# A change to a kernel

A Trainium2 kernel in raw Bass. Each change is traced through the code before it is run; then its result is given, and at the end why.

## The inputs

The reference program's inputs, by name, type and shape:

~~~text
x: float32 [3125, 256]
src: int32 [103125]
dst: int32 [103125]
L0_gnn_Wq: float32 [256, 256]
L0_gnn_Wk: float32 [256, 256]
L0_gnn_Wv: float32 [256, 256]
L0_gnn_ln_g: float32 [256]
L0_gnn_ln_b: float32 [256]
L0_gnn_W1: float32 [256, 1024]
L0_gnn_b1: float32 [1024]
L0_gnn_alpha: float32 [1024]
L0_gnn_W2: float32 [1024, 256]
L0_gnn_b2: float32 [256]
L0_mix_Wqkv: float32 [768, 256]
L0_mix_bqkv: float32 [768]
L0_mix_Wproj: float32 [256, 256]
L0_mix_bproj: float32 [256]
L0_mix_temperature: float32 [1, 8, 1, 1]
L0_ffn_Wr: float32 [256, 8]
L0_ffn_br: float32 [8]
L0_ffn_ln_g: float32 [8, 256]
L0_ffn_ln_b: float32 [8, 256]
L0_ffn_W1: float32 [8, 256, 1024]
L0_ffn_b1: float32 [8, 1024]
L0_ffn_W2: float32 [8, 1024, 256]
L0_ffn_b2: float32 [8, 256]
~~~

## The kernel

This version passes the check below. Parts that the changes do not touch are left out, as marked.

~~~python
from contextlib import ExitStack
import numpy as np
import concourse.bass as bass
from concourse import mybir
F32 = mybir.dt.float32
BF16 = mybir.dt.bfloat16
I32 = mybir.dt.int32
ALU = mybir.AluOpType
ACT = mybir.ActivationFunctionType
AX = mybir.AxisListType
ds = bass.ds
N = 3125
F = 256
FC = F // 128
TP = 125
NT = N // TP
U = 5
HG = 4
DG = F // HG
HM = 8
DM = F // HM
# ... lines 22 to 33 left out
L = 8
NB = -(-EDGES // L)
# ... lines 36 to 43 left out
RING = 4
DROP = -1e30
COEF_MICRO = 9 * (NT + 1)
KEEP = 3
Q_MICRO = COEF_MICRO + KEEP + 2
HW = HM // 2 * V1
# ... lines 50 to 56 stand in the diff
BIG = 1e30
EPS = 1e-5
SCALE = float(DM) ** 0.25
MIX_BLOCKS = ((2, 3, 4), (5, 0, 1))
PAD_DST = 4000
# ... lines 62 to 64 left out
class Order:
    def __init__(self, eng, sem, base=0):
        self.eng, self.sem, self.base, self.n = eng, sem, base, 0
    def __call__(self, ins):
        ins.then_inc(self.sem, 1)
        self.n += 1
        self.eng.wait_ge(self.sem, self.base + self.n)
def bcast(ap, *shape):
    return ap.broadcast_to(list(shape))
def over_tiles(eng, body, n=NT, unroll=U):
# ... lines 75 to 82 left out
def within(x, count):
    return not isinstance(x, int) or x < count
def wait(eng, sem, value):
    if not isinstance(value, int) or value > 0:
        eng.wait_ge(sem, value)
def psum_turn(u, j):
    return u if j == 0 else u - 1
class Memory:
# ... lines 91 to 97 left out
        for sem in self.held:
            self.nc.gpsimd.sem_clear(sem)
            self.nc.release_semaphore(sem)
    def sb(self, name, shape, dt=F32):
        return self.stack.enter_context(self.nc.sbuf_tensor(name, list(shape), dt))
    def ps(self, name, shape, dt=F32):
        return self.stack.enter_context(self.nc.psum_tensor(name, list(shape), dt))
    def sem(self, name):
        self.held.append(self.nc.alloc_semaphore(name))
        return self.held[-1]
    def gather_sems(self, name, n):
        return [self.nc.alloc_semaphore(f"{name}{i}") for i in range(n)]
    def sems(self, name, n):
        return [self.sem(f"{name}{i}") for i in range(n)]
# ... lines 112 to 122 left out
def stage_project(nc, a, t, m):
    mean, rstd = m.sb("mean", [TP, NT]), m.sb("rstd", [TP, NT])
    wqkv = m.sb("wqkv", [128, FC, 3 * F])
    with Memory(nc) as s:
# ... lines 127 to 131 left out
        x_in, w_in, c_in = s.sems("x_in", U), s.sem("w_in"), s.sem("c_in")
        turned, drained, stats_done = s.sem("turned"), s.sem("drained"), s.sem("stats_done0")
# ... lines 134 to 137 left out
        def _(sp):
            sp.dma_start(t.ident[:, :], a["c_ident"]).then_inc(c_in, 16)
            sp.dma_start(t.identb[:, :], a["c_identb"]).then_inc(c_in, 16)
            sp.dma_start(wst[:, :, :], a["L0_mix_Wqkv"].rearrange("(o p) f -> p o f", p=128)).then_inc(w_in, 16)
            sp.dma_start(wpst[:, :, :], a["L0_mix_Wproj"].rearrange("(o p) f -> p o f", p=128)).then_inc(w_in, 16)
            sp.dma_start(t.late_bias[:, 0:2 * F], a["L0_mix_bqkv"][F:3 * F].partition_broadcast(TP)).then_inc(w_in, 16)
            sp.dma_start(t.late_bias[:, 2 * F:3 * F], a["L0_mix_bqkv"][0:F].partition_broadcast(TP)).then_inc(w_in, 16)
            for i, name in enumerate(("L0_gnn_Wk", "L0_gnn_Wv", "L0_gnn_Wq")):
                sp.dma_start(wqkv[:, :, i * F:(i + 1) * F], a[name].rearrange("(k p) n -> p k n", p=128)).then_inc(w_in, 16)
            sp.dma_start(t.iota[:, :], a["c_iota"][0, 0:128].partition_broadcast(128)).then_inc(c_in, 16)
            sp.dma_start(t.pcol[:, :], a["c_unused"]).then_inc(c_in, 16)
            sp.wait_ge(w_in, 7 * 16)
            sp.wait_ge(c_in, 4 * 16)
        @block.scalar
        def _(act):
            for part in range(U):
                at = slice(part * U, (part + 1) * U)
                for rows in (slice(0, WIDE), slice(WIDE, TP)):
                    act.dma_start(t.x_all[rows, at, :], a["x"].rearrange("(t p) f -> p t f", p=TP)[rows, at, :]
                                  ).then_inc(x_in[part], 16)
# ... lines 158 to 160 left out
        def _(pe):
            pe.wait_ge(c_in, 4 * 16)
            pe.wait_ge(w_in, 7 * 16)
            for i, (what, b, c) in enumerate(banks):
                if i >= 4:
                    pe.wait_ge(drained, i - 3)
                if what == "mix":
                    for j, o in enumerate(MIX_BLOCKS[c]):
                        last = pe.transpose(tp[i % 4][:, j * 128:(j + 1) * 128],
                                            wst[:, o, b * 128:(b + 1) * 128], t.ident[:, :])
                else:
                    for j in range(2):
                        last = pe.transpose(tp[i % 4][:, j * 128:(j + 1) * 128],
                                            wpst[:, j, b * 128:(b + 1) * 128], t.ident[:, :])
                last.then_inc(turned, 1)
        @block.vector
        def _(dve):
            order = Order(dve, dve_order)
            def drain(i):
                what, b, c = banks[i]
                dve.wait_ge(turned, i + 1)
# ... lines 182 to 186 left out
            for part in range(U):
                dve.wait_ge(x_in[part], 2 * 16)
                for u in range(part * U, (part + 1) * U):
                    dve.bn_stats(st[:, u, :], t.x_all[:, u, :]).then_inc(stats_done, 1)
# ... lines 191 to 199 left out
    with Memory(nc) as s:
        R = 3
# ... lines 202 to 214 left out
        rows = s.sb("b_rows", [1, 3, TILES])
        count, count_w = s.sb("count", [1, N_STEPS]), s.sb("count_w", [NT, N_STEPS])
        win_end, win_id = s.sb("win_end", [NT, 1]), s.sb("win_id", [NT, 1])
        before, last_tile = s.sb("before", [NT, TILES]), s.sb("last_tile", [NT, 3])
        passed = s.sb("passed", [NT, N_STEPS])
        step_row = s.sb("step_row", [1, 2, N_STEPS])
        turn_ps = [s.ps(f"turn_ps{i}", [128, FC, TP]) for i in range(2)]
# ... lines 222 to 226 left out
        xn_ready, turned, xnT_ready, kv_made, kv_ready, q_made, q_ready = (
            s.sem("p_" + x) for x in ("xn", "turned", "xnT", "kv_made", "kv", "q_made", "q"))
        xn_out, kv_out, q_out = (s.sems(x, R) for x in ("xn_out", "kv_out", "q_out"))
# ... lines 230 to 234 left out
        def _(sp):
            full = EDGES // (NBP * L)
            for at, name, pad in zip(edges, ("src", "dst"), (1, 0)):
                for k in range(2):
                    first = k * L
                    left = EDGES - first - full * NBP * L
                    whole = a[name][first:first + full * NBP * L].rearrange("(p c) -> p c", c=NBP * L)
                    for rows in (slice(0, WIDE), slice(WIDE, full)):
                        sp.dma_start(at[k][rows, :], whole[rows, :]).then_inc(edge_in, 16)
# ... lines 244 to 372 left out
        def _(pe):
            def turn(u):
                pe.wait_ge(xn_ready, u + 1)
                wait(pe, xnT_ready, u - 1)
                for k in range(FC):
                    last = pe.transpose(turn_ps[u % 2][:, k, :], xn_t[u % R][0:TP, k * 128:(k + 1) * 128], t.ident[0:TP, 0:TP])
                last.then_inc(turned, 1)
# ... lines 380 to 404 left out
        self.arrived, self.src, self.grow, self.factor, self.turn_ps = arrived, src, grow, factor, turn_ps
# ... lines 406 to 476 left out
def stage_edges_and_mix(nc, a, t):
    x = t.mix
    with Memory(nc) as s:
        ring = t.ring
        blocks = [s.sb(f"blocks{i}", [128, T3W], BF16) for i in range(3)]
        q_win = [s.sb(f"q_win{i}", [128, F]) for i in range(3)]
        later = [s.sb(f"later{i}", [128, 128], BF16) for i in range(2)]
# ... lines 484 to 517 left out
        turn_ps = bank_t[0:3 * DM, :].bitcast(BF16).rearrange("p (h n) -> p h n", h=HM)
# ... lines 519 to 532 left out
        y_ps, norm_ps = ([b[:, at:at + FC * TP].rearrange("p (k n) -> p k n", k=FC) for b in y_banks] for at in (0, FC * TP))
# ... lines 534 to 537 left out
        compared, found, idx_ready, spread_ready, find_read, placed = (
            s.sem("e_" + n) for n in ("compared", "found", "idx", "spread", "find_read", "placed"))
        q_ready, q_read, reduced, scored, top_ready, less_ready, exp_ready, val_ready, act_val_ready, folded, folding, sum_ready, part_ready, carrier = (
            s.sem("e_" + n) for n in ("q", "q_read", "reduced", "scored", "top", "less", "exp", "val", "act_val", "folded", "folding", "sum", "part", "carrier"))
        level_split, level_in = s.sem("level_split"), s.sem("level_in")
        c_in, x_in, added, iotas = s.sem("mixc_in"), s.sems("q_x_in", 2), s.sem("added"), s.sem("iotas")
# ... lines 544 to 547 left out
        qT_ready, qf_ready, qphi_ready, y_summed, log_ready, inv_ready, y_ready, out_ready, biased_ready = (
# ... lines 549 to 556 left out
        def _(pool):
            for n in range(TILES):
# ... lines 559 to 562 left out
                for e in range(L):
                    pool.indirect_dma_start(out=ring[:, n % RING, e, :], out_offset=None, in_=t.kv_tab,
                                            in_offset=bass.IndirectOffsetOnAxis(ap=idx[n % 6][:, e:e + 1], axis=0)
                                            ).then_inc(landed[n % RING * 2 + e // (L // 2)], 16)
        @block.sync
        def _(sp):
            def load_blocks(n):
                wait(sp, found, n - 2)
                first = load_step(sp, t.first_block, n, NB - 1)
                sp.dma_start(blocks[n % 3][1:128, :], t.t3[ds(first, 127), :]).then_inc(blocks_in[n % 3], 16)
                sp.dma_start(blocks[n % 3][0:1, :], t.t3[ds(first + T3R, 1), :]).then_inc(blocks_in[n % 3], 16)
            def load_q(n):
                wait(sp, q_ready, n - 2)
                first = load_step(sp, t.first_node, n, N - 1)
# ... lines 577 to 605 left out
        def _(dve):
# ... lines 607 to 702 left out
            def coef(h):
# ... lines 704 to 718 left out
                elif h == HM + 1:
# ... lines 720 to 730 left out
                    last = x.slv_acc[0:1, 2, :, :].rearrange("p a (h e) -> p a h e", h=HM // 2)
# ... lines 732 to 845 left out
        def _(act):
# ... lines 847 to 851 left out
            def weigh_slot(n, e):
                act.wait_ge(exp_ready, n + 1)
                act.wait_ge(landed[n % RING * 2 + 1], 16 * (L // 2) * (n // RING + 1))
                for h in range(HG):
                    one = act.activation(val[n % 2][:, e, h, 0:DG], ring[:, n % RING, e, F + h * DG:F + (h + 1) * DG], ACT.Copy,
# ... lines 857 to 926 left out
        def _(pe):
# ... lines 928 to 961 left out
            def k_last(u, k):
                if u >= 0 and k > 0:
# ... lines 964 to 970 left out
                    last = u == NT - 1
# ... lines 972 to 1005 left out
            def turn(u):
                wait(pe, biased_ready, u - 1)
                for b in range(FC):
                    pe.transpose(qT_ps[:, b, :], q_.unit[u % 2][:, b * 128:(b + 1) * 128], t.ident[0:TP, 0:TP])
                q_.pe_turn(pe, u, t.identb).then_inc(q_.turned, 1)
# ... lines 1011 to 1084 left out
def stage_merge(nc, a, t):
# ... lines 1086 to 1089 left out
    with Memory(nc) as s:
# ... lines 1091 to 1094 left out
        run = s.sb("run", [TILES, HG, 128])
# ... lines 1096 to 1212 left out
        def _(dve):
# ... lines 1214 to 1260 left out
            for b in range(N_STEPS // RUN):
                _, window = nc.values_load_multi_w_load_instructions(t.step_w[0:1, b * RUN:(b + 1) * RUN], [mybir.EngineType.DVE],
                                                                     min_val=0, max_val=NT - 1)
# ... lines 1264 to 1285 left out
    f.w1 = spare[:, 8:10, :, :].rearrange("p s j f -> p (s j f)").rearrange("p (k n) -> p k n", k=FC)
    f.w2 = spare[:, 10:12, :, :].rearrange("p s j f -> p (s j) f")
    f.zeros = spare[:, 12:14, :, :].rearrange("p s j f -> p (s j f)")[:, 0:F]
    f.cols_in = m.sb("g_cols_in", [2 * HB, 128])
    f.gamma, f.beta, f.b2 = m.sb("gamma", [TP, F]), m.sb("beta", [TP, F]), m.sb("g_b2", [TP, F])
    f.wr, f.br = m.sb("wr", [128, FC, NEX]), m.sb("br", [TP, NEX])
    f.small_in, f.w_in, f.xn_in = m.sem("g_small_in"), m.sem("g_w_in"), m.sem("g_xn_in")
    f.zeros_ready, f.zero_out = m.sem("zeros_ready"), m.sem("zero_out")
    return f
def stage_graph_ffn(nc, a, t):
    with Memory(nc) as s:
        spare = t.ring[:, :, :, :].rearrange("p r s f -> p (r s f)").rearrange("p (s j f) -> p s j f", j=4, f=F)
        f = t.ffn
        w1, w2, cols_in, gamma, beta, b2, wr, br = f.w1, f.w2, f.cols_in, f.gamma, f.beta, f.b2, f.wr, f.br
# ... lines 1300 to 1318 left out
        y_ps, logit_ps = s.ps("gy_ps", [TP, F]), s.ps("logit_ps", [TP, NEX])
        cols_turned, cols_ready, carrier = s.sem("g_cols_turned"), s.sem("g_cols_ready"), s.sem("g_carrier")
# ... lines 1321 to 1325 left out
        r1_turned, r1T_ready, h_ready, biased, y_ready, z_turned, zT_ready, logit_ready = (
# ... lines 1327 to 1337 left out
        def _(dve):
# ... lines 1339 to 1342 left out
            def join(b, tile):
                u, j, _ = tile
                dve.wait_ge(counted[b], u + 1)
                dve.sem_inc(carrier, 1)
# ... lines 1347 to 1351 left out
            def body(at):
# ... lines 1353 to 1400 left out
                if after:
                    u, j, _ = after
                    dve.wait_ge(y_ready, u + 1)
                    dve.tensor_tensor(plus[:, :], y_ps[:, :], b2[:, :], ALU.add).then_inc(plus_ready, 1)
                if end:
                    u, j, _ = end
                    dve.wait_ge(fin_ready, u + 1)
                    dve.tensor_tensor(t.x_all[:, u, :], t.x_all[:, u, :], fin[:, :], ALU.add).then_inc(x_ready, 1)
# ... lines 1409 to 1427 left out
                if join_x:
                    u, j, _ = join_x
                    dve.wait_ge(x_ready, u + 1)
                    dve.sem_inc(carrier, 1)
                    dve.bn_stats(st[2][j][:, :], t.x_all[:, u, :]).then_inc(counted[2], 1)
                if residual:
                    u, j, i = residual
                    dve.wait_ge(weighted, u + 1)
                    dve.tensor_tensor(s0[j][:, :], branch[j][:, :], t.xn_all[:, u, :], ALU.add).then_inc(s0_ready, 1)
# ... lines 1437 to 1450 left out
            dve.tensor_copy(cols[:, :, :], z_ps[:, 0, 0:2 * HB].rearrange("p (c b) -> p c b", c=2)).then_inc(cols_ready, 1)
# ... lines 1452 to 1454 left out
        def _(act):
            act.preload_act_table(ACT.Sqrt)
            def root(b, tile):
                if tile:
                    u, j, _ = tile
                    act.wait_ge(var_ready[b], u + 1)
                    act.activation(std[b][j][:, :], mv[b][j][:, 1:2], ACT.Sqrt, bias=eps[:, :]).then_inc(std_ready[b], 1)
            def body(at):
                if at(-5):
                    u, j, _ = at(-5)
                    act.wait_ge(z_turned, u + 1)
                    act.activation(zT[:, :, :], z_ps[:, :, :], ACT.Copy).then_inc(zT_ready, 1)
                if at(1):
                    u, j, _ = at(1)
                    act.wait_ge(r1_turned, u + 1)
                    act.activation(r1T[:, :, :], r1_ps[:, :, :], ACT.Copy).then_inc(r1T_ready, 1)
                if at(4):
                    u, j, _ = at(4)
                    act.wait_ge(den_inv, u + 1)
                    for h in range(HG):
                        one = act.activation(branch[j][:, h * DG:(h + 1) * DG], t.acc[:, u, h * (DG + 1):h * (DG + 1) + DG], ACT.Copy,
                                             scale=den[j][:, 1, h:h + 1])
                    one.then_inc(weighted, 1)
                if at(1):
                    u, j, i = at(1)
                    act.wait_ge(h_ready, u + 1)
                    for b in range(HB):
                        one = act.activation(hid[j][:, b, :], hid_ps[j % 2][:, b // 4, (b % 4) * TP:(b % 4 + 1) * TP],
                                             ACT.Identity, bias=cols[:, 0, b:b + 1])
                    one.then_inc(biased, 1)
                root(3, at(-4))
                root(1, at(-1))
                root(2, at(-3))
                root(0, at(3))
            over_pipeline(act, body)
        @block.tensor
        def _(pe):
            pe.wait_ge(f.small_in, 6 * 16)
            pe.transpose(z_ps[:, 0, 0:2 * HB], cols_in[:, :], t.ident[0:2 * HB, 0:2 * HB]).then_inc(cols_turned, 1)
            pe.wait_ge(cols_ready, 1)
            pe.wait_ge(f.w_in, 3 * 16)
            def body(at):
                if at(-5):
                    u, j, _ = at(-5)
                    pe.wait_ge(z_ready, u + 1)
                    wait(pe, zT_ready, u)
                    for k in range(FC):
                        mm = pe.transpose(z_ps[:, k, :], z[j][:, k * 128:(k + 1) * 128], t.ident[0:TP, 0:TP])
                    mm.then_inc(z_turned, 1)
                if at(1):
                    u, j, _ = at(1)
                    pe.wait_ge(r1_ready, u + 1)
                    wait(pe, r1T_ready, u)
                    for k in range(FC):
                        mm = pe.transpose(r1_ps[:, k, :], r1[j][:, k * 128:(k + 1) * 128], t.ident[0:TP, 0:TP])
                    mm.then_inc(r1_turned, 1)
                if at(-5):
                    u, j, _ = at(-5)
                    pe.wait_ge(zT_ready, u + 1)
                    wait(pe, logit_read, u)
                    for k in range(FC):
                        mm = pe.matmul(logit_ps[:, :], zT[:, k, :], wr[:, k, :], start=(k == 0), stop=(k == FC - 1))
                    mm.then_inc(logit_ready, 1)
                if at(1):
                    u, j, _ = at(1)
                    pe.wait_ge(r1T_ready, u + 1)
                    wait(pe, biased, psum_turn(u, j))
                    for b in range(HB):
                        for k in range(FC):
                            mm = pe.matmul(hid_ps[j % 2][:, b // 4, (b % 4) * TP:(b % 4 + 1) * TP], w1[:, k, b * 128:(b + 1) * 128],
                                           r1T[:, k, :], start=(k == 0), stop=(k == FC - 1))
                    mm.then_inc(h_ready, 1)
                if at(0):
                    u, j, _ = at(0)
                    pe.wait_ge(act_ready, u + 1)
                    wait(pe, plus_ready, u)
                    for b in range(HB):
                        mm = pe.matmul(y_ps[:, :], hid[j][:, b, :], w2[:, b, :], start=(b == 0), stop=(b == HB - 1))
                    mm.then_inc(y_ready, 1)
            over_pipeline(pe, body)
# ... lines 1535 to 1559 stand in the diff
            tri = s.sb("tri", [TP, TP])
            tile_at = s.sb("tile_at", [1, NMT])
            tab_in = s.sb("tab_in", [NEX * HB + 2 * NEX * FC, 128])
            more, same = s.sb("more", [TP, NT, NEX, NEX]), s.sb("same", [TP, NT, NEX, NEX])
            rank = s.sb("rank", [TP, NT, NEX])
            pick = s.sb("pick", [TP, 3, NT, NEX])
            prod = s.sb("r_prod", [TP, 2, NT, NEX])
            best = s.sb("best", [TP, 2, NT])
            diff, p2, den = s.sb("diff", [TP, NT]), s.sb("p2", [TP, NT]), s.sb("r_den", [TP, NT])
            tot, upto, at = s.sb("tot", [TP, NEX, NT]), s.sb("upto", [TP, NEX, NT]), s.sb("at", [TP, NEX, NT])
            size, size_i = s.sb("size", [TP, 4, NEX]), s.sb("size_i", [TP, 2, NEX], I32)
            pos_f = s.sb("pos_f", [TP, 2, NT])
            past = s.sb("past", [1, NMT, NEX])
            tile_f = s.sb("tile_f", [1, 2, NMT])
            weight = s.sb("weight", [TP, 2, NT])
            pos = s.sb("pos", [TP, 2, 2, NT], I32)
# ... lines 1576 to 1583 stand in the diff
            tab_ps = s.ps("tab_ps", [128, 128])
# ... lines 1585 to 1593 stand in the diff
            def _(sp):
                for ap, name in ((before, "c_before"), (keep, "c_keep")):
                    sp.dma_start(ap[:, :], a[name][0, :].partition_broadcast(TP)).then_inc(c_in, 16)
                sp.dma_start(tri[:, :], a["c_tri"]).then_inc(c_in, 16)
                sp.dma_start(tile_at[:, :], a["c_tile_at"]).then_inc(c_in, 16)
                sp.dma_start(node[:, :], a["c_win_node"]).then_inc(c_in, 16)
                sp.dma_start(unused[:, :], a["c_unused"]).then_inc(c_in, 16)
                lo = NEX * HB
# ... lines 1602 to 1613 stand in the diff
                pe.wait_ge(c_in, 9 * 16)
                rows_ = NEX * HB + 2 * NEX * FC
                pe.transpose(tab_ps[:, 0:rows_], tab_in[:, :], t.ident[0:rows_, 0:rows_]).then_inc(tab_turned, 1)
                pe.wait_ge(picked, 1)
                flat = pick[:, 2, :, :].rearrange("p t e -> p (t e)")
                pe.matmul(pre_ps[:, :, :].rearrange("p t e -> p (t e)"), tri[:, :], flat, start=True, stop=True)
                pe.matmul(tot_ps[:, :, :].rearrange("p t e -> p (t e)"), t.ones[0:TP, 0:TP], flat, start=True, stop=True
                          ).then_inc(counted, 1)
                for part in range(U):
                    pe.wait_ge(lo_ready, part + 1)
                    pe.wait_ge(node_put, part * 2 + 2)
                    pe.wait_ge(weight_put, part + 1)
                    for u in range(part * CT, (part + 1) * CT):
                        for c in range(2):
                            mm = pe.matmul(inv_ps[:, :, :].rearrange("p k h -> p (k h)"), hot_lo[:, c, u, :],
                                           put[:, c, u, :, :].rearrange("p k h -> p (k h)"), start=(u == 0 and c == 0),
                                           stop=(u == NT - 1 and c == 1))
                mm.then_inc(placed, 1)
            @block.scalar
            def _(act):
# ... lines 1634 to 1637 left out
                for part in range(U):
                    act.wait_ge(hi_ready, part + 1)
                    for u in range(part * CT, (part + 1) * CT):
                        for c in range(2):
                            one = act.activation(put[:, c, u, 1, :], hot_hi[:, c, u, :], ACT.Copy, scale=weight[:, c, u:u + 1])
                    one.then_inc(weight_put, 1)
            @block.vector
            def _(dve):
                order = Order(dve, dve_order)
                L = t.logits
# ... lines 1648 to 1659 left out
                dve.sem_inc(picked, 1)
# ... lines 1661 to 1664 left out
                dve.sem_inc(diff_ready, 1)
# ... lines 1666 to 1669 left out
                dve.sem_inc(weight_ready, 1)
# ... lines 1671 to 1680 left out
                order(dve.tensor_tensor_scan(size[:, 2, :], t.ones[0:TP, 0:NEX], size[:, 1, :], 0.0, ALU.mult, ALU.add))
                order(dve.tensor_tensor(size[:, 3, :], size[:, 2, :], size[:, 1, :], ALU.subtract))
                order(dve.tensor_tensor(at[:, :, :], upto[:, :, :], tot[:, :, :], ALU.subtract))
                order(dve.tensor_tensor(at[:, :, :], at[:, :, :], bcast(size[:, 3, :].unsqueeze(2), TP, NEX, NT), ALU.add))
# ... lines 1685 to 1691 left out
                order(dve.tensor_tensor(lo[:, :, :], pos_f[:, :, :], hi[:, :, :], ALU.subtract))
                order(dve.tensor_scalar(hi[:, :, :], hi[:, :, :], 1.0 / 128, None, ALU.mult))
                def tiles():
                    order(dve.tensor_tensor(past[:, :, :], bcast(size[0:1, 2, :].unsqueeze(1), 1, NMT, NEX),
                                            bcast(tile_at[:, :].unsqueeze(2), 1, NMT, NEX), ALU.is_le))
# ... lines 1697 to 1703 stand in the diff
                                      bcast(hi[:, :, at_].unsqueeze(3), TP, 2, CT, HALVES), ALU.is_equal).then_inc(hi_ready, 1)
                    dve.tensor_tensor(hot_lo[:, :, at_, :], bcast(t.iota[0:TP, :].unsqueeze(1).unsqueeze(1), TP, 2, CT, 128),
                                      bcast(lo[:, :, at_].unsqueeze(3), TP, 2, CT, 128), ALU.is_equal).then_inc(lo_ready, 1)
                    if part == 1:
                        tiles()
                dve.wait_ge(tab_turned, 1)
                lo_ = NEX * HB
                dve.tensor_copy(table[:, :, 0:HB], tab_ps[:, 0:lo_].rearrange("p (e b) -> p e b", b=HB))
                for c in range(2):
                    dve.tensor_copy(table[:, :, HB + c * FC:HB + (c + 1) * FC],
                                    tab_ps[:, lo_ + c * NEX * FC:lo_ + (c + 1) * NEX * FC].rearrange("p (e k) -> p e k", k=FC))
# ... lines 1715 to 1726 stand in the diff
                for part in range(U):
                    pool.wait_ge(hi_ready, part + 1)
                    at_ = slice(part * CT, (part + 1) * CT)
# ... lines 1730 to 1882 stand in the diff
                hidden(0, 0, 0)
                over_experts(pe, body)
def mix_memory(m):
    x = Shared()
# ... lines 1887 to 1898 left out
def build(nc, a, out):
    def dram(name, shape, dt=F32):
        return nc.dram_tensor(name, shape, dt, kind="Internal").ap()
    t = Shared()
    t.kv_tab, t.q_tab, t.xn_dram = dram("kv_tab", (N, 2 * F)), dram("q_tab", (N + 128, F)), dram("xn_dram", (N, F))
    t.t3 = dram("t3", (T3R + 128 * NBP, T3W), BF16)
    t.parts = dram("parts", (TILES * 128, HG * (DG + 1)))
# ... lines 1906 to 1924 stand in the diff
            t.m_all = e.sb("m_all", [128, TILES, HG])
            with Memory(nc) as q:
                t.mix = mix_memory(q)
                with Memory(nc) as w:
                    stage_project(nc, a, t, w)
                t.ring = q.sb("ring", [128, RING, L, 2 * F])
                stage_edges_and_mix(nc, a, t)
            t.ring = e.sb("g_ring", [128, RING, L, 2 * F])
            t.work = e.sb("work", [128, HB * TP + U * F])
# ... lines 1934 to 1979 left out
~~~

## The check

Each version is built for the chip and then run in the instruction-level simulator with its race detector on. The run must end, and the outputs must be finite and agree with the reference within bounds. A version can fail by a data race, a semaphore race, a deadlock, NaN or inf, wrong values, a read of memory that it has not written, or a refusal by the build. The simulator fills memory that was never written with NaN and refuses most reads of bytes that still belong to an earlier tile. The race detector takes semaphore waits and drains, with what follows from them, as order. Queue order serves between TensorE's matmuls and transposes, except in the row-tile case below; on another engine it does not order a compute instruction's write after an earlier compute instruction's read, whatever the distance. It also counts as data races, when nothing orders them, two engines on one PSUM bank and 32-partition quadrant, reads included; two matmuls from different row tiles of one tiling mode into one bank and quadrant; and two Pool instructions in which different Q7 cores both read or both write the same 16 partitions, the cores being counted from each operand's start partition. A wait on an engine's compute instruction covers its earlier compute instructions. Most reads of SBUF or PSUM bytes last written under another tensor's name are refused, padding included.

## Change 1, to the kernel above

~~~diff
--- before.py
+++ after.py
@@ -50,7 +50,10 @@
 NEX = 8
 HID = 4 * F
 HB = HID // 128
-MT = 256
+MT = 128
+XB = 4
+RES = 4
+SW = HB + 2 * FC + F
 NMT = (2 * N + NEX * (MT - 1)) // MT
 ROWS = NMT * MT
 HALVES = ROWS // 128
@@ -1535,25 +1538,16 @@
 def stage_experts(nc, a, t, out):
     with Memory(nc) as m:
         tile_ex = m.sb("tile_ex", [1, NMT], I32)
-        table = m.sb("ex_table", [128, NEX, HB + 2 * FC])
-        w1 = [m.sb(f"e_w1{i}", [128, FC, HID]) for i in range(2)]
-        w2 = [m.sb(f"e_w2{i}", [128, HB, F]) for i in range(2)]
-        b2 = [m.sb(f"e_b2{i}", [128, F]) for i in range(2)]
-        w1_in, w2_in, b2_in = (m.sems("e_" + x, 2) for x in ("w1_in", "w2_in", "b2_in"))
-        xr = [m.sb(f"xr{i}", [128, 2, F]) for i in range(2)]
-        from_row, to_row = m.sb("from_row", [128, HALVES], I32), m.sb("to_row", [128, HALVES], I32)
-        share = m.sb("share", [128, NMT, 2])
-        x_in = m.gather_sems("e_x_in", 2)
-        def gather(pool, n):
-            for half in range(2):
-                at = n * 2 + half
-                pool.indirect_dma_start(out=xr[n % 2][:, half, :], out_offset=None, in_=t.rows,
-                                        in_offset=bass.IndirectOffsetOnAxis(ap=from_row[:, at:at + 1], axis=0)).then_inc(x_in[n % 2], 16)
-        def load_first(sp, ex, par):
-            sp.dma_start(w1[par][:, :, :], a["L0_ffn_W1"].rearrange("e (k p) n -> e p k n", p=128)[ex]).then_inc(w1_in[par], 16)
-        def load_second(sp, ex, par):
-            sp.dma_start(w2[par][:, :, :], a["L0_ffn_W2"].rearrange("e (b p) n -> e p b n", p=128)[ex]).then_inc(w2_in[par], 16)
-            sp.dma_start(b2[par][:, :], a["L0_ffn_b2"][ex].partition_broadcast(128)).then_inc(b2_in[par], 16)
+        table = m.sb("ex_table", [128, NEX, SW])
+        w1 = m.sb("e_w1_all", [128, NEX, FC, HID])
+        w2 = m.sb("e_w2_all", [128, NEX, HB, F])
+        w_in, b2_in = m.sems("e_w_in", NEX), m.sem("e_b2_in")
+        xr = [m.sb(f"xr{i}", [128, F]) for i in range(XB)]
+        from_row, to_row = m.sb("from_row", [128, NMT], I32), m.sb("to_row", [128, NMT], I32)
+        share = m.sb("share", [128, NMT, 1])
+        def load_weights(sp, ex):
+            sp.dma_start(w1[:, ex, :, :], a["L0_ffn_W1"].rearrange("e (k p) n -> e p k n", p=128)[ex]).then_inc(w_in[ex], 16)
+            sp.dma_start(w2[:, ex, :, :], a["L0_ffn_W2"].rearrange("e (b p) n -> e p b n", p=128)[ex]).then_inc(w_in[ex], 16)
         with Memory(nc) as s:
             before = s.sb("e_before", [TP, NEX * NEX])
             keep = s.sb("keep", [TP, NEX * NT])
@@ -1576,8 +1570,10 @@
             lo, hi = s.sb("lo", [TP, 2, NT]), s.sb("hi", [TP, 2, NT])
             node = s.sb("node", [TP, NT])
             unused = s.sb("unused", [128, 1])
-            hot_lo, hot_hi = s.sb("hot_lo", [TP, 2, NT, 128]), s.sb("hot_hi", [TP, 2, NT, HALVES])
-            put = s.sb("put", [TP, 2, NT, 2, HALVES])
+            late_w1, late_w2 = (x[0:TP, RES:NEX, :, :].rearrange("p e k n -> p (e k n)") for x in (w1, w2))
+            hot_lo = late_w2[:, 0:2 * NT * 128].rearrange("p (c u l) -> p c u l", c=2, u=NT)
+            put = late_w1[:, 0:4 * NT * HALVES].rearrange("p (c u k h) -> p c u k h", c=2, u=NT, k=2)
+            hot_hi = s.sb("hot_hi", [TP, 2, NT, HALVES])
             found = s.sb("r_found", [128, 3, HALVES])
             inv_ps = s.ps("inv_ps", [128, 2, HALVES])
             pre_ps, tot_ps = s.ps("pre_ps", [TP, NT, NEX]), s.ps("tot_ps", [TP, NT, NEX])
@@ -1585,9 +1581,8 @@
             c_in, dve_order, picked, counted, diff_ready, p2_ready, tab_turned = (
                 s.sem("r_" + x) for x in ("c_in", "order", "picked", "counted", "diff", "p2", "tab"))
             lo_ready, hi_ready, node_ready, weight_ready = (s.sem(x) for x in ("lo_ready", "hi_ready", "node_ready", "weight_ready"))
-            node_put, weight_put, placed, from_ready, carrier = (
-                s.sem("r_" + x) for x in ("node_put", "weight_put", "placed", "from_ready", "carrier"))
-            tiles_known = s.sem("tiles_known")
+            node_put, weight_put, placed = (
+                s.sem("r_" + x) for x in ("node_put", "weight_put", "placed"))
             CT = NT // U
             block = s.block()
             @block.sync
@@ -1602,12 +1597,10 @@
                 sp.dma_start(tab_in[0:lo, :], a["L0_ffn_b1"].rearrange("e (b p) -> (e b) p", p=128)).then_inc(c_in, 16)
                 sp.dma_start(tab_in[lo:lo + NEX * FC, :], a["L0_ffn_ln_g"].rearrange("e (k p) -> (e k) p", p=128)).then_inc(c_in, 16)
                 sp.dma_start(tab_in[lo + NEX * FC:, :], a["L0_ffn_ln_b"].rearrange("e (k p) -> (e k) p", p=128)).then_inc(c_in, 16)
-                sp.wait_ge(tiles_known, 1)
-                for n in range(2):
-                    ex = sp.value_load(tile_ex[0:1, n:n + 1], min_val=0, max_val=NEX - 1)
-                    load_first(sp, ex, n)
-                    if n == 0:
-                        load_second(sp, ex, n)
+                for ex in range(RES):
+                    load_weights(sp, ex)
+                    if ex == 0:
+                        sp.dma_start(table[:, :, HB + 2 * FC:], a["L0_ffn_b2"].partition_broadcast(128)).then_inc(b2_in, 16)
                 sp.wait_ge(t.sum_out, NT * 16)
             @block.tensor
             def _(pe):
@@ -1697,7 +1690,6 @@
                     order(dve.tensor_reduce(tile_f[:, 0, :], past[:, :, :], AX.X, ALU.add))
                     order(dve.tensor_scalar(tile_f[:, 1, :], tile_f[:, 0, :], float(NEX - 1), None, ALU.min))
                     order(dve.tensor_copy(tile_ex[:, :], tile_f[:, 1, :]))
-                    dve.sem_inc(tiles_known, 1)
                 for part in range(U):
                     at_ = slice(part * CT, (part + 1) * CT)
                     dve.tensor_tensor(hot_hi[:, :, at_, :], bcast(t.iota[0:TP, 0:HALVES].unsqueeze(1).unsqueeze(1), TP, 2, CT, HALVES),
@@ -1715,12 +1707,11 @@
                 dve.wait_ge(placed, 1)
                 order(dve.tensor_scalar(found[:, 0, :], inv_ps[:, 0, :], -1.0, 0.0, ALU.add, ALU.max))
                 order(dve.tensor_copy(from_row[:, :], found[:, 0, :]))
-                dve.sem_inc(from_ready, 1)
                 order(dve.scalar_tensor_tensor(found[:, 1, :], inv_ps[:, 0, :], 0.0, bcast(unused[:, :], 128, HALVES), ALU.is_equal,
                                                ALU.mult))
                 order(dve.tensor_tensor(found[:, 2, :], found[:, 1, :], inv_ps[:, 0, :], ALU.add))
                 order(dve.tensor_copy(to_row[:, :], found[:, 2, :]))
-                order(dve.tensor_copy(share[:, :, :], inv_ps[:, 1, :].rearrange("p (n h) -> p n h", h=2)))
+                order(dve.tensor_copy(share[:, :, :], inv_ps[:, 1, :].unsqueeze(2)))
             @block.gpsimd
             def _(pool):
                 pool.wait_ge(node_ready, 1)
@@ -1730,153 +1721,144 @@
                     for c in range(2):
                         pool.tensor_tensor(put[:, c, at_, 0, :], hot_hi[:, c, at_, :], bcast(node[:, at_].unsqueeze(2), TP, CT, HALVES),
                                            ALU.mult).then_inc(node_put, 1)
-                pool.wait_ge(t.rows_out, NT * 16)
-                pool.wait_ge(from_ready, 1)
-                pool.sem_inc(carrier, 1)
-                for n in range(2):
-                    gather(pool, n)
         with Memory(nc) as s:
-            yw = [s.sb(f"e_yw{i}", [128, 2, F]) for i in range(2)]
-            small = [s.sb(f"small{i}", [128, HB + 2 * FC]) for i in range(2)]
+            yw = [s.sb(f"e_yw{i}", [128, F]) for i in range(2)]
+            small = [s.sb(f"small{i}", [128, SW]) for i in range(4)]
             xT = [s.sb(f"e_xT{i}", [128, FC, MT]) for i in range(2)]
             hT = [s.sb(f"e_hT{i}", [128, HB, MT]) for i in range(2)]
-            y = s.sb("e_y", [128, 2, F])
-            turn_ps = [s.ps(f"e_turn{i}", [128, FC, MT]) for i in range(2)]
-            h_ps = s.ps("e_h", [128, HB, MT])
-            y_ps = s.ps("e_yps", [128, 2, 512])
-            y_out, copied, y_weighted, carrier = s.gather_sems("e_y_out", 2), s.sem("copied"), s.sem("e_y_weighted"), s.sem("e_carrier")
-            small_ready, turned, xT_ready, h_ready, h_read, y_ready, y_read = (
-                s.sem("e_" + x) for x in ("small", "turned", "xT", "h", "h_read", "y", "y_read"))
+            y = s.sb("e_y", [128, F])
+            now1 = [s.sb(f"e_now1{i}", [128, FC, HID]) for i in range(2)]
+            now2 = [s.sb(f"e_now2{i}", [128, HB, F]) for i in range(2)]
+            turn_ps = [s.ps(f"e_turn{i}", [128, 4, MT]) for i in range(2)]
+            h_ps = [s.ps(f"e_h{i}", [128, HB, MT]) for i in range(2)]
+            y_ps = [s.ps(f"e_yps{i}", [128, 512]) for i in range(2)]
+            x_in, y_out = s.gather_sems("e_x_in", XB), s.gather_sems("e_y_out", 1)[0]
+            copied, y_weighted, carrier, w_have = s.sem("copied"), s.sem("e_y_weighted"), s.sem("e_carrier"), s.sem("e_w_have")
+            small_ready, turned, xT_ready, h_ready, h_read, y_ready, y_read, now1_ready, now2_ready = (
+                s.sem("e_" + x) for x in ("small", "turned", "xT", "h", "h_read", "y", "y_read", "now1_ready", "now2_ready"))
             block = s.block()
+            PAIRS = HB // 2
             def over_experts(eng, body):
-                for par in range(2):
-                    body(par, par, 0, False)
-                with eng.Fori(1, NMT // 2 - 1) as i:
-                    for par in range(2):
-                        body(i * 2 + par, par, i, False)
-                for par in range(2):
-                    body(NMT - 2 + par, par, NMT // 2 - 1, par == 1)
+                for j in range(4):
+                    body(j, j, 0)
+                with eng.Fori(1, NMT // 4 - 1) as i:
+                    for j in range(4):
+                        body(i * 4 + j, j, i)
+                for j in range(4):
+                    body(NMT - 4 + j, j, NMT // 4 - 1)
+            def later(n, j, i, d):
+                return n + d, (j + d) % 4, i + (j + d) // 4
             @block.sync
             def _(sp):
-                def first(n, par):
-                    if isinstance(n, int) and n < 2:
-                        return
-                    ex = sp.value_load(tile_ex[0:1, ds(n, 1)], min_val=0, max_val=NEX - 1)
-                    wait(sp, h_ready, (n - 1) * (HB // 2))
-                    load_first(sp, ex, par)
-                def body(n, par, i, last):
-                    if not last:
-                        first(n + 1, 1 - par)
-                    if isinstance(n, int) and n < 1:
-                        return
-                    ex = sp.value_load(tile_ex[0:1, ds(n, 1)], min_val=0, max_val=NEX - 1)
-                    wait(sp, y_read, n - 1)
-                    load_second(sp, ex, par)
-                over_experts(sp, body)
-                for par in range(2):
-                    sp.wait_ge(y_out[par], NMT // 2 * 32)
+                for ex in range(RES, NEX):
+                    load_weights(sp, ex)
+                for ex in range(NEX):
+                    sp.wait_ge(w_in[ex], 2 * 16)
+                    sp.sem_inc(w_have, 1)
+                sp.wait_ge(y_out, NMT * 16)
                 sp.dma_start(out[:, :].rearrange("(p c) f -> p (c f)", p=TP), t.x_sum[1:1 + N, :].rearrange("(p c) f -> p (c f)", p=TP)
                              ).then_inc(copied, 16)
                 sp.wait_ge(copied, 16)
             @block.gpsimd
             def _(pool):
-                pool.wait_ge(turned, 1)
+                def gather(n):
+                    pool.indirect_dma_start(out=xr[n % XB][:, :], out_offset=None, in_=t.rows,
+                                            in_offset=bass.IndirectOffsetOnAxis(ap=from_row[:, n:n + 1], axis=0)).then_inc(x_in[n % XB], 16)
+                pool.wait_ge(t.rows_out, NT * 16)
                 pool.sem_inc(carrier, 1)
-                gather(pool, 2)
+                for n in range(XB):
+                    gather(n)
                 for n in range(NMT):
-                    par = n % 2
-                    if n + 3 < NMT:
-                        pool.wait_ge(turned, n + 2)
+                    if n + XB < NMT:
+                        pool.wait_ge(turned, n + 1)
                         pool.sem_inc(carrier, 1)
-                        gather(pool, n + 3)
-                    pool.wait_ge(y_weighted, n * 2 + 2)
-                    for half in range(2):
-                        if half:
-                            pool.wait_ge(y_out[par], n // 2 * 32 + 16)
-                        elif n:
-                            pool.wait_ge(y_out[1 - par], (n + 1) // 2 * 32)
-                        pool.sem_inc(carrier, 1)
-                        at = n * 2 + half
-                        pool.indirect_dma_start(out=t.x_sum, out_offset=bass.IndirectOffsetOnAxis(ap=to_row[:, at:at + 1], axis=0),
-                                                in_=yw[par][:, half, :], in_offset=None, compute_op=ALU.add).then_inc(y_out[par], 16)
+                        gather(n + XB)
+                    pool.wait_ge(y_weighted, n + 1)
+                    if n:
+                        pool.wait_ge(y_out, n * 16)
+                    pool.sem_inc(carrier, 1)
+                    pool.indirect_dma_start(out=t.x_sum, out_offset=bass.IndirectOffsetOnAxis(ap=to_row[:, n:n + 1], axis=0),
+                                            in_=yw[n % 2][:, :], in_offset=None, compute_op=ALU.add).then_inc(y_out, 16)
             @block.vector
             def _(dve):
-                def prepare(n, par, i):
+                def prepare(n, j, i):
                     ex = dve.value_load(tile_ex[0:1, ds(n, 1)], min_val=0, max_val=NEX - 1)
-                    dve.wait_ge(h_read, n * (HB // 2))
+                    dve.tensor_scalar(small[j][:, :], table[:, ex, :], 0.0, None, ALU.add).then_inc(small_ready, 1)
                     dve.wait_ge(turned, n + 1)
-                    dve.tensor_scalar(small[par][:, :], table[:, ex, :], 0.0, None, ALU.add).then_inc(small_ready, 1)
                     dve.wait_ge(small_ready, n + 1)
+                    wait(dve, h_ready, (n - 1) * PAIRS)
                     for k in range(FC):
-                        one = dve.tensor_scalar(xT[par][:, k, :], turn_ps[par][:, k, :], small[par][:, HB + k:HB + k + 1],
-                                                small[par][:, HB + FC + k:HB + FC + k + 1], ALU.mult, ALU.add)
+                        one = dve.tensor_scalar(xT[j % 2][:, k, :], turn_ps[j % 2][:, k, :], small[j][:, HB + k:HB + k + 1],
+                                                small[j][:, HB + FC + k:HB + FC + k + 1], ALU.mult, ALU.add)
                     one.then_inc(xT_ready, 1)
-                def body(n, par, i, last):
+                    dve.wait_ge(w_have, ex + 1)
+                    dve.tensor_copy(now1[j % 2][:, :, :], w1[:, ex, :, :]).then_inc(now1_ready, 1)
+                def body(n, j, i):
                     if within(n + 2, NMT):
-                        prepare(n + 2, par, i + 1)
-                    wait(dve, y_out[par], i * 32)
-                    wait(dve, y_weighted, n * 2)
-                    dve.wait_ge(b2_in[par], i * 16 + 16)
+                        prepare(*later(n, j, i, 2))
+                    wait(dve, y_out, (n - 1) * 16)
+                    wait(dve, y_weighted, n)
                     dve.wait_ge(y_ready, n + 1)
-                    dve.tensor_tensor(y[:, :, :], y_ps[:, :, 0:F], bcast(b2[par][:, :].unsqueeze(1), 128, 2, F), ALU.add
-                                      ).then_inc(y_read, 1)
+                    dve.tensor_tensor(y[:, :], y_ps[j % 2][:, 0:F], small[j][:, HB + 2 * FC:SW], ALU.add).then_inc(y_read, 1)
                     dve.wait_ge(y_read, n + 1)
-                    for half in range(2):
-                        dve.tensor_scalar(yw[par][:, half, :], y[:, half, :], share[:, n, half:half + 1], None, ALU.mult
-                                          ).then_inc(y_weighted, 1)
+                    dve.tensor_scalar(yw[j % 2][:, :], y[:, :], share[:, n, :], None, ALU.mult).then_inc(y_weighted, 1)
+                dve.wait_ge(b2_in, 16)
                 for n in range(2):
                     prepare(n, n, 0)
                 over_experts(dve, body)
             @block.scalar
             def _(act):
                 act.preload_act_table(ACT.Gelu)
-                act.sem_inc(h_read, HB // 2)
-                def gelus(n, par):
+                def second(n, j, i):
+                    ex = act.value_load(tile_ex[0:1, ds(n, 1)], min_val=0, max_val=NEX - 1)
+                    act.wait_ge(w_have, ex + 1)
+                    wait(act, y_ready, n - 1)
+                    act.activation(now2[j % 2][:, :, :].rearrange("p b f -> p (b f)"), w2[:, ex, :, :].rearrange("p b f -> p (b f)"),
+                                   ACT.Copy).then_inc(now2_ready, 1)
+                def gelus(n, j, i):
                     act.wait_ge(small_ready, n + 1)
                     for b in range(HB):
                         if b % 2 == 0:
-                            act.wait_ge(h_ready, n * (HB // 2) + b // 2 + 1)
-                        gelu = act.activation(hT[par][:, b, :], h_ps[:, b, :], ACT.Gelu, bias=small[par][:, b:b + 1])
+                            act.wait_ge(h_ready, n * PAIRS + b // 2 + 1)
+                        gelu = act.activation(hT[j % 2][:, b, :], h_ps[j % 2][:, b, :], ACT.Gelu, bias=small[j][:, b:b + 1])
                         if b % 2:
                             gelu.then_inc(h_read, 1)
-                def body(n, par, i, last):
-                    if not last:
-                        gelus(n + 1, 1 - par)
-                gelus(0, 0)
+                def body(n, j, i):
+                    if within(n + 1, NMT):
+                        gelus(*later(n, j, i, 1))
+                    if within(n + 2, NMT):
+                        second(*later(n, j, i, 2))
+                gelus(0, 0, 0)
+                for n in range(2):
+                    second(n, n, 0)
                 over_experts(act, body)
             @block.tensor
             def _(pe):
-                def turn(n, par, i):
-                    pe.wait_ge(x_in[par], i * 32 + 32)
-                    for half in range(2):
-                        for k in range(FC):
-                            mm = pe.transpose(turn_ps[par][:, k, half * 128:(half + 1) * 128], xr[par][:, half, k * 128:(k + 1) * 128],
-                                              t.ident[:, :])
+                def turn(n, j, i):
+                    pe.wait_ge(x_in[j], i * 16 + 16)
+                    for k in range(FC):
+                        mm = pe.transpose(turn_ps[j % 2][:, k, :], xr[j][:, k * 128:(k + 1) * 128], t.ident[:, :])
                     mm.then_inc(turned, 1)
-                def hidden(n, par, i):
-                    pe.wait_ge(w1_in[par], i * 16 + 16)
+                def hidden(n, j, i):
+                    pe.wait_ge(now1_ready, n + 1)
                     pe.wait_ge(xT_ready, n + 1)
                     for b in range(HB):
-                        if b % 2 == 0:
-                            pe.wait_ge(h_read, n * (HB // 2) + b // 2 + 1)
                         for k in range(FC):
-                            mm = pe.matmul(h_ps[:, b, :], w1[par][:, k, b * 128:(b + 1) * 128], xT[par][:, k, :],
+                            mm = pe.matmul(h_ps[j % 2][:, b, :], now1[j % 2][:, k, b * 128:(b + 1) * 128], xT[j % 2][:, k, :],
                                            start=(k == 0), stop=(k == FC - 1))
                         if b % 2:
                             mm.then_inc(h_ready, 1)
-                def body(n, par, i, last):
+                def body(n, j, i):
                     if within(n + 2, NMT):
-                        turn(n + 2, par, i + 1)
-                    if not last:
-                        hidden(n + 1, 1 - par, i + par)
-                    pe.wait_ge(w2_in[par], i * 16 + 16)
-                    wait(pe, y_read, n)
+                        turn(*later(n, j, i, 2))
+                    if within(n + 1, NMT):
+                        hidden(*later(n, j, i, 1))
+                    pe.wait_ge(now2_ready, n + 1)
+                    wait(pe, y_read, n - 1)
                     for b in range(HB):
                         if b % 2 == 0:
-                            pe.wait_ge(h_read, (n + 1) * (HB // 2) + b // 2 + 1)
-                        for half in range(2):
-                            mm = pe.matmul(y_ps[:, half, 0:F], hT[par][:, b, half * 128:(half + 1) * 128], w2[par][:, b, :],
-                                           start=(b == 0), stop=(b == HB - 1))
+                            pe.wait_ge(h_read, n * PAIRS + b // 2 + 1)
+                        mm = pe.matmul(y_ps[j % 2][:, 0:F], hT[j % 2][:, b, :], now2[j % 2][:, b, :], start=(b == 0), stop=(b == HB - 1))
                     mm.then_inc(y_ready, 1)
                 for n in range(2):
                     turn(n, n, 0)
@@ -1906,19 +1888,19 @@
     t.rows = dram("rows", (N, F))
     t.x_sum = dram("x_sum", (1 + N + 128, F))
     with Memory(nc) as m:
-        x_buf = m.sb("x_buf", [128, NT, F])
-        t.x_all, t.xnT = x_buf[0:TP, :, :], x_buf[:, :, 0:FC * TP]
-        xn_buf = m.sb("xn_buf", [128, NT, F])
-        t.xn_all = xn_buf[0:TP, :, :]
-        t.x_buf, t.xn_buf = x_buf, xn_buf
-        t.w_late = xn_buf[:, 0:6, :].rearrange("p (k b) f -> p k (b f)", k=FC)
-        t.late_bias = xn_buf[0:TP, 6:9, :].rearrange("p b f -> p (b f)")
         t.ident, t.identb = m.sb("ident", [128, 128]), m.sb("identb", [128, 128], BF16)
         t.ones, t.iota, t.pcol = m.sb("ones", [128, 128]), m.sb("iota", [128, 128]), m.sb("pcol", [128, 1])
-        t.wproj = m.sb("wproj", [128, FC, F])
         t.logits = m.sb("logits", [TP, NT, NEX])
         t.rows_out, t.sum_out = m.sem("rows_out"), m.sem("sum_out")
         with Memory(nc) as e:
+            x_buf = e.sb("x_buf", [128, NT, F])
+            t.x_all, t.xnT = x_buf[0:TP, :, :], x_buf[:, :, 0:FC * TP]
+            xn_buf = e.sb("xn_buf", [128, NT, F])
+            t.xn_all = xn_buf[0:TP, :, :]
+            t.x_buf, t.xn_buf = x_buf, xn_buf
+            t.w_late = xn_buf[:, 0:6, :].rearrange("p (k b) f -> p k (b f)", k=FC)
+            t.late_bias = xn_buf[0:TP, 6:9, :].rearrange("p b f -> p (b f)")
+            t.wproj = e.sb("wproj", [128, FC, F])
             t.first_block, t.first_node = e.sb("first_block", [1, TILES], I32), e.sb("first_node", [1, TILES], I32)
             t.step_g, t.step_w = e.sb("step_g", [1, N_STEPS], I32), e.sb("step_w", [1, N_STEPS], I32)
             t.nneg = e.sb("nneg", [128, TILES + 2])
~~~

### Trace

1. The diff, hunk by hunk.
 - Constants: `MT` 256 to 128, new `XB`, `RES`, `SW`. `NMT` = (6250+1016)//128 = 56, `ROWS` 7168, `HALVES` 56.
 - `stage_experts` memory: `table` widens to 268, all eight experts' `w1`/`w2` resident, `xr` four of [128,F], `share` [128,56,1].
 - Routing: `hot_lo` and `put` become views of experts 4 to 7; the loads of experts 0 to 3 and b2 move before `sp.wait_ge(t.sum_out, NT * 16)`; `tiles_known`, `from_ready` and the first gathers go.
 - Expert loop: four-way unroll, `now1`/`now2` copies, two `h_ps`, two `y_ps`, two `turn_ps`, new semaphores.
 - `build`: `x_buf`, `xn_buf`, `wproj` move from `m` to the inner `e`.

2. Space. `w1` and `w2`: 8·2·1024·4 = 65536 bytes each. `table` 8576, `xr` 4096, `tile_ex`, row indices and `share` 896. The outer buffers printed come to about 2.6 KB. Second scope: `yw` 2048, `small` 4288, `xT` 2048, `hT` 8192, `y` 1024, `now1`+`now2` 32768, that is 50368. The total is near 197.6 KB of about 212,800 bytes, so it fits with about 15 KB spare.

3. Views. Experts 4..7 of `w2` hold 4·8·256 = 8192 elements; `hot_lo` needs 2·25·128 = 6400. Of `w1`, also 8192; `put` needs 4·25·56 = 5600. The early loads run over `range(RES)`, experts 0 to 3, so those bytes are disjoint. The late loads sit in the next block, and DVE has passed `dve.wait_ge(placed, 1)` before the routing block ends. No overlap remains on the printed lines, given a block end that joins the engines.

4. Is `x_buf` still being read when its bytes are reused? `x_buf` starts soon after the outer 2.6 KB, and in `stage_experts` `table` and `w1` would land over the same addresses. The weight DMAs are issued before `sp.wait_ge(t.sum_out, NT * 16)`. If the stores counted by `sum_out` read `t.x_all`, nothing printed orders them with the new loads, since DMAs on one queue do not order one another. The stores themselves and any wait at the end of the graph stage are in left-out lines. It stays a strong possibility, not a proof.

5. Trip counts. `over_experts`: n = 0..3, the loop i = 1..12 gives 4..51, the tail 52..55. `later(3,3,0,2)` gives n 5, j 1, i 1, which is right. At n = 54, `within(56, 56)` is false, so no prepare runs past the end.

6. Gathers. Gather n+4 into `xr[n % XB]` follows `pool.wait_ge(turned, n + 1)`; PE waits on `x_in[j]` at `i * 16 + 16`. For n = 5: j 1, i 1, value 32, the second gather on that semaphore. Good.

7. Weights. SP waits both loads of an expert, then increments `w_have`; DVE and ACT wait `ex + 1` before reading `w1[:, ex]` or `w2[:, ex]`. `now1[j % 2]` is overwritten in prepare(n) after `wait(dve, h_ready, (n - 1) * PAIRS)`, when hidden(n-2) is finished. `now2` waits `y_ready` n-1, so the matmuls of tile n-2 are over. Both are closed.

8. `small[j]` is rewritten in prepare(n) ahead of that prepare's waits. Body n-3 waited `y_ready` n-2, whose matmuls waited all gelus of n-3, so gelus(n-4) have read their bias. DVE's own read of n-4 was covered by a `y_read` wait. `hT` for gelus(n+1) is protected by second(n+1), which waited `y_ready` n. `yw` waits `y_out` (n-1)·16. These hold.

9. PSUM layout. `turn_ps`: 4·128·4 = 2048 bytes, one bank each. `h_ps`: 8·128·4 = 4096, two banks each. `y_ps`: one bank each. That makes 2+4+2 = 8 banks, exactly full. `turn_ps[n%2]` is rewritten by turn(n+2) after hidden(n) waited `xT_ready` n+1; `y_ps` by `y_read` n-1.

10. `h_ps` inside one tile. Before, a row b took 256·4 = 1024 bytes, so a pair b, b+1 filled one bank and the per-pair `h_ready` handed over a whole bank. Now a row is 512 bytes, so b = 0..3 share a bank. For tile 0, PE writes b 0 and 1, then `mm.then_inc(h_ready, 1)`, and goes on to b 2 and 3 in the same bank on the same 128 partitions. The diff removed the inner `h_read` wait, so nothing pauses PE there.

11. ACT: `act.wait_ge(h_ready, n * PAIRS + b // 2 + 1)` with n 0, b 0 is 1. Its activation reads `h_ps[0][:, 0, :]` while PE may write `h_ps[0][:, 2, :]`. Does another wait order them? `small_ready` comes before hidden even starts, `now1_ready` and `xT_ready` gate PE earlier, and `h_read` is consulted only at the y matmuls. None orders ACT's b 0 read against PE's b 2 write. The Trainium skill states in its PSUM page that TensorE writing and ScalarE reading one bank and quadrant collide even at disjoint columns. The same happens at b 4,5 against 6,7, in every tile.

12. Deadlock check. y(n) needs `now2_ready` n+1 from second(n), issued two bodies earlier, and gelus(n), issued one body earlier. prepare(n+1) needs turn(n+1), which PE issues first in its body n-1, and hidden(n-1), already issued. No cycle appears.

13. Forecast. The shared `h_ps` bank of step 11 is unordered on every schedule and shown in full by printed lines. The `x_buf` reuse of step 4, if real, would come earlier and be the same kind of failure. No build refusal or hang was found. The forecast is a data race, with the PSUM bank conflict between PE and ACT as the certain one.

Verdict before the run: it fails with a data race (chance of passing: 4 in 100).

### Result

The version failed with a data race.

~~~text
RaceCondition: Single-core race (core 0)
WRITE(e_w1_all) without proper synchronization with prior op READ(x_buf) that updates sum_out to 144, but this WRITE only waited on sum_out >= 0. Both are SDMA packets (numbered per (queue, engine) ring, over the whole run, in the order their producers registered them): prior is packets on HWDGE queue of SP (qSPDynamicHW) engines 0,1,2,3,4 (#629 on engine 0); current is packets on HWDGE queue of SP (qSPDynamicHW) engines 0,1,2,3,4,5,6,7,8,9,10,11,12,13,14,15 (#672 on engine 0): the two DMAs spray these bytes over their engines differently (or the simulator does not know which engine moves whic [cut]
Prior Instruction I-34804 :  SP DMACopy wait:S[g_x]>=9 out=[dt.float32@x_sum_set+256256:[[256, 125], [1, 256]]] in=[dt.float32@x_buf_set+2048:[[6400, 125], [1, 256]]] queue=qSPDynamicHW mode=Copy oob_is_err=True cce_op=AluOpType.bypass single_packet=False ant_dge_precooked=True  update:S[sum_out]+=16
Current Instruction I-37201 :  SP DMACopy out=[dt.float32@e_w1_all_set:[[16384, 128], [1024, 2], [1, 1024]]] in=[dt.float32@L0_ffn_W1_set:[[1024, 128], [131072, 2], [1, 1024]]] queue=qSPDynamicHW mode=Copy oob_is_err=True cce_op=AluOpType.bypass single_packet=False ant_dge_precooked=True  update:S[e_w_in0]+=16
~~~

## Trying a fix

Step 4: `e_w1_all` loads overwrite `x_buf` before its ninth store, `sum_out` 144, is awaited; the message is cut. SP and DVE need complete `sum_out` and `rows_out` before writing reused bytes; row stores likely read `xn_buf`. Step 11's bank also needs ACT to await all four rows.

~~~diff
--- before.py
+++ after.py
@@ -1588,4 +1588,6 @@
             @block.sync
             def _(sp):
+                sp.wait_ge(t.sum_out, NT * 16)
+                sp.wait_ge(t.rows_out, NT * 16)
                 for ap, name in ((before, "c_before"), (keep, "c_keep")):
                     sp.dma_start(ap[:, :], a[name][0, :].partition_broadcast(TP)).then_inc(c_in, 16)
@@ -1602,5 +1604,4 @@
                     if ex == 0:
                         sp.dma_start(table[:, :, HB + 2 * FC:], a["L0_ffn_b2"].partition_broadcast(128)).then_inc(b2_in, 16)
-                sp.wait_ge(t.sum_out, NT * 16)
             @block.tensor
             def _(pe):
@@ -1637,4 +1638,6 @@
             @block.vector
             def _(dve):
+                dve.wait_ge(t.sum_out, NT * 16)
+                dve.wait_ge(t.rows_out, NT * 16)
                 order = Order(dve, dve_order)
                 L = t.logits
@@ -1819,6 +1822,6 @@
                     act.wait_ge(small_ready, n + 1)
                     for b in range(HB):
-                        if b % 2 == 0:
-                            act.wait_ge(h_ready, n * PAIRS + b // 2 + 1)
+                        if b % 4 == 0:
+                            act.wait_ge(h_ready, n * PAIRS + b // 2 + 2)
                         gelu = act.activation(hT[j % 2][:, b, :], h_ps[j % 2][:, b, :], ACT.Gelu, bias=small[j][:, b:b + 1])
                         if b % 2:
~~~

Both store counts reach 25 * 16 before SP or DVE writes a reused byte; Pool and ACT start their `put` writes behind DVE's `hi_ready`. For `h_ps`, ACT waits counts 2 and 4 of each tile, so PE has left the bank, and `hidden` waits on no gelu of its own tile, so no cycle forms. No space is added. The risk is another fault in the expert loop or in left-out routing lines that assume the old `MT`. Chance of passing: 77 in 100.

The patched version passed the check.

The pass shows the patched order clears the check; it was not run on a chip. It cures the fault but adds more order than needed: the waits also hold back SP's constant loads and all DVE routing work, giving up their overlap with the stores. That row stores read `xn_buf` was a guess at left-out lines. Pool's later `rows_out` wait is now redundant. No run tested the `rows_out` waits, the DVE waits or the `h_ready` hunk alone.

## Why change 1 failed

The rule comes from the message and the Trainium skill's DMA page: DMAs on one queue are not ordered across the engines they run on. Within one ring, that is one queue of one engine, a later packet's write does come after an earlier packet's read, but the message puts the store of `x_buf` on engines 0 to 4 and the weight load on engines 0 to 15. Here the load therefore had to be held by a wait that shows the stores complete, such as one for their full completion count. In the earlier kernel `x_buf` stayed allocated in `m`, so its bytes never went to the weights. A chip could store weights into `x_sum`; not run.

The trace in hindsight. The forecast was right, but the final step ranked another fault as the certain one. The reported cause is in step 4, "It stays a strong possibility, not a proof"; the stores' source was in left-out lines, and the message settles that doubt.

Step 1 overstates in "the loads of experts 0 to 3 and b2 move before": the earlier `load_first` loads of two tiles and `load_second` load of one already stood ahead of that wait. What changed was how many loads stand there and the memory they fill, and `tiles_known` went.

Step 4 gives its reason too broadly in "DMAs on one queue do not order one another": a later write in the same ring does follow an earlier read. Its conclusion stands, because the two DMAs are spread over their engines differently.

The second fault, steps 10 and 11, is sound: four rows of 512 bytes fill one 2048-byte bank. In the patched version ACT waits at `if b % 4 == 0` for both pairs of the bank. No run shows that conflict.

To carry over. When a buffer moves to a scope that closes earlier, list the DMAs still reading it and check that every first write into the reused bytes, by a DMA or by an engine, is ordered after their completion, for example by a wait for their full completion count. Queue order alone, with no wait at all, can stand in for that only where the read and the later write of the same bytes share a ring.
